# A change to a kernel

A Trainium2 kernel in raw Bass. Each change is traced through the code before it is run; then its result is given, and at the end why.

## The inputs

From the reference program:

~~~python
kernel_name = 'mk_sandwich_d1_jaxref_r4_8b3aa0'
~~~

The reference program's inputs, by name, type and shape:

~~~text
L0_attn_x: float32 [4, 1024, 256]
L0_attn_Wq: float32 [256, 256]
L0_attn_bq: float32 [256]
L0_attn_Wk: float32 [256, 256]
L0_attn_bk: float32 [256]
L0_attn_Wv: float32 [256, 256]
L0_attn_bv: float32 [256]
L0_attn_Wp: float32 [256, 256]
L0_attn_bp: float32 [256]
L0_ffn_w1_w: float32 [1024, 256]
L0_ffn_w1_s: float32 [1024]
L0_ffn_w2_w: float32 [1024, 256]
L0_ffn_w2_s: float32 [1024]
L0_ffn_h1_w: float32 [1024, 1024]
L0_ffn_h1_s: float32 [1024]
L0_ffn_h2_w: float32 [1024, 1024]
L0_ffn_h2_s: float32 [1024]
L0_ffn_w3_w: float32 [256, 1024]
L0_ffn_w3_s: float32 [256]
~~~

## The kernel

This version passes the check below. Parts that the changes do not touch are left out, as marked.

~~~python
from contextlib import ExitStack
from dataclasses import dataclass
import concourse.bass as bass
from concourse import mybir
F32 = mybir.dt.float32
F32R = mybir.dt.float32r
BF16 = mybir.dt.bfloat16
I32 = mybir.dt.int32
ACT = mybir.ActivationFunctionType
ALU = mybir.AluOpType
AX = mybir.AxisListType
P = 128
BATCH, SEQ, DIM = 4, 1024, 256
HEADS, HEAD_DIM = 16, 16
HIDDEN = 1024
TOKENS = BATCH * SEQ
BLK = 512
BLOCKS = TOKENS // BLK
TILES = BLK // P
CT = DIM // P
QK = 2 * CT
HT = HIDDEN // P
QUAD = 4
QUADS = BATCH * HEADS // QUAD
ST = SEQ // P
QROWS = QUAD * HEAD_DIM
VCOLS = HEAD_DIM + 1
VQUAD = QUAD * VCOLS
HALF = 64
# ... lines 30 to 34 left out
BATCH_BLOCKS = SEQ // BLK
# ... lines 36 to 67 left out
W_ALL = W3_AT + HT * DIM
LAYERS, HK, HM = 2, HT // 2, HIDDEN // 2
HB = BLK // 2
SUM_KINDS = ("S3", "S1", "S2", "S4")
SUM_UNITS = LAYERS * HK * len(SUM_KINDS)
STREAMED = ("S2", "S3", "S4")
# ... lines 74 to 104 left out
class TailInput:
    y: object
    sums: object
    x1: object
    zn: object
# ... lines 110 to 113 left out
    y_loaded: object
    inverted: object
    y_done: object
    x_loaded: object
@dataclass
class First:
    part: object
    v_aug: object
    v_stored: object
# ... lines 123 to 145 stand in the diff
    return st[hh * HALF + i * HEAD_DIM:hh * HALF + (i + 1) * HEAD_DIM, :, :].bitcast(F32)
def load_row(eng, qk_scr, st, z, i, hh, g, done, tokens=slice(0, SEQ)):
    rows = qk_scr[PART[z][i], z, bass.ds(g * QROWS, QROWS), tokens].rearrange("(j h d) t -> h d j t", h=2, d=HEAD_DIM)[hh]
    eng.dma_start(rows_of(st, hh, i)[:, :, tokens], rows).then_inc(done, 16)
def load_stacks(sp, qk_scr, q, k, g, done):
    for i in range(PARTS):
        for hh in range(2):
            load_row(sp, qk_scr, k, 1, i, hh, g, done)
            load_row(sp, qk_scr, q, 0, i, hh, g, done)
def load_v(sp, v_scr, quads, g, u):
    sp.dma_start(quads.v[u][:, :, :], v_scr[bass.ds(g * P, P), :, :]).then_inc(quads.loaded[u], 16)
def load_quad(sp, qk_scr, v_scr, quads, g, u):
    load_stacks(sp, qk_scr, quads.q[u], quads.k[u], g, quads.loaded[u])
    load_v(sp, v_scr, quads, g, u)
# ... lines 160 to 166 left out
def layer(nc, x, attn_w, attn_wT, attn_b, attn_b_rows, ffn_w, ffn_s, ffn_s3, out):
# ... lines 168 to 171 left out
    qk_scr = scratch("qk_scr", (2, 2, BATCH * DIM, SEQ), F32)
    v_scr = scratch("v_scr", (QUADS * P, ST, VQUAD), F32)
    m_scr = scratch("m_scr", (2, BATCH * HEADS, SEQ), F32)
    y_scr = scratch("y_scr", (QUADS * P, SEQ), F32)
    w_scr = scratch("w_scr", (P, W_ALL), F32)
    sum_scr = scratch("sum_scr", (LAYERS * len(STREAMED), P, HK * HM), F32)
    inv_scr = scratch("inv_scr", (HEADS, BLK), F32)
    with ExitStack() as keep, ExitStack() as until_ffn:
        def right(name, shape, dt):
            return until_ffn.enter_context(nc.sbuf_tensor(name, shape, dt, side="right"))
        def sb(name, shape, dt):
            return keep.enter_context(nc.sbuf_tensor(name, shape, dt))
# ... lines 184 to 198 left out
        quads = Quads(
# ... lines 200 to 208 left out
        with ExitStack() as until_w:
            first = First(
                part=[[until_w.enter_context(nc.sbuf_tensor(f"part{s}{u}", [P, QK, BLK], F32R)) for u in range(BATCH_BLOCKS)]
                      for s in range(2)],
                v_aug=[until_w.enter_context(nc.sbuf_tensor(f"v_aug{u}", [P, HEADS // QUAD, TILES, QUAD, VCOLS], F32))
# ... lines 214 to 217 left out
            spent = project(nc, x, attn_w, attn_wT, attn_b, attn_b_rows, ffn_s, ffn_s3, c, qk_scr, v_scr, m_scr, quads, first)
        W = sb("W", [P, W_ALL], F32R)
        tail_in = TailInput(
            y=sb("y", [P, CT, BLK], F32),
            sums=sb("sums", [P, CT, BLK], F32),
            x1=sb("x1_0", [P, TILES, DIM], F32),
            zn=sb("zn", [P, TILES, DIM], F32),
# ... lines 225 to 227 left out
            y_stored=[keep.enter_context(nc.semaphore(f"y_stored{u}")) for u in range(2)],
            y_loaded=keep.enter_context(nc.semaphore("y_loaded")),
            inverted=keep.enter_context(nc.semaphore("inverted")),
# ... lines 231 to 237 stand in the diff
def project(nc, x, attn_w, attn_wT, attn_b, attn_b_rows, ffn_s, ffn_s3, const, qk_scr, v_scr, m_scr, quads,
            first):
    signs, alpha, bias, ident, eps, gather = (const.signs, const.alpha, const.bias, const.ident, const.eps,
                                              const.gather)
    x_blk = x_by_block(x)
    qk_rows = qk_scr.rearrange("s z (b c p) t -> s b c p z t", p=P, c=CT)
    v_rows = v_scr.rearrange("(b q p) s n -> b q p s n", p=P, q=HEADS // QUAD)
    with ExitStack() as ctx:
        def sb(name, shape, dt):
            return ctx.enter_context(nc.sbuf_tensor(name, shape, dt))
        def sem(name):
            return ctx.enter_context(nc.semaphore(name))
        part, v_aug = first.part, first.v_aug
# ... lines 251 to 254 left out
        qk = [sb(f"qk{u}", [P, QK, BLK], F32) for u in range(BATCH_BLOCKS)]
# ... lines 256 to 339 left out
        def _(sp):
            def store(s, u, c, done):
                sp.dma_start(qk_rows[s, 0, c, :, :, u * BLK:(u + 1) * BLK],
                             part[s][u][:, 2 * c:2 * c + 2, :].bitcast(F32)).then_inc(done, 16)
            def load_first_v(u):
                sp.wait_ge(aug_done, u + 1)
                sp.dma_start(quads.v[0][:, TILES * u:TILES * (u + 1), :],
                             v_aug[u][:, 0, :, :, :].rearrange("p t j n -> p t (j n)")).then_inc(first.v_loaded, 16)
# ... lines 348 to 354 left out
            for i in range(2):
                sp.dma_start(const.bias_row[:, i, :], attn_b_rows[i].partition_broadcast(P)).then_inc(small_loaded, 16)
            sp.dma_start(const.out_row[:, :], ffn_s3.partition_broadcast(P)).then_inc(small_loaded, 16)
# ... lines 358 to 388 left out
        def _(dve):
# ... lines 390 to 398 left out
            def normalise(u):
                dve.wait_ge(std_done, u + 1)
                dve.reciprocal(rstd[:, :], std[:, :]).then_inc(rstd_done, 1)
                dve.wait_ge(rstd_done, u + 1)
                for t in range(TILES):
                    dve.tensor_scalar(x_norm[u][:, t, :], x_in[u][:, t, :], mean_var[:, t, 0:1],
                                      rstd[:, t:t + 1], ALU.subtract, ALU.mult).then_inc(norm_done, 1)
# ... lines 406 to 510 left out
        def _(act):
# ... lines 512 to 523 left out
            def high_of_qk(u, c):
                slots = slice(2 * c, 2 * c + 2)
                act.wait_ge(qk_copied, QK * u + 2 * c + 2)
                act.activation(part[0][u][:, slots, :], qk[u][:, slots, :], ACT.Copy).then_inc(high_by_act, 1)
# ... lines 528 to 553 left out
            act.activation(square[1][:, 2:4, :], qk[1][:, 2:4, :], ACT.Square).then_inc(squared_by_act, 1)
# ... lines 555 to 566 left out
        def _(pe):
# ... lines 568 to 624 left out
            sum_squares(1)
            pe.wait_ge(top_done, 1)
            pe.transpose(top_ps, top[:, :], ident[0:2 * HEADS, 0:2 * HEADS]).then_inc(top_turned, 1)
# ... lines 628 to 634 stand in the diff
    v_rows = v_scr.rearrange("(b q p) s n -> b q p s n", p=P, q=HEADS // QUAD)
    x_blk = x_by_block(x)
    q_st, k_st, v_st, loaded, stored = quads.q, quads.k, quads.v, quads.loaded, quads.stored
    m_loaded, shift, shift_stored = quads.m_loaded, quads.shift, quads.shift_stored
    signs, ident = const.signs, const.ident
    xb, x_hi, x_lo = tail_in.zn, tail_in.x2_hi, tail_in.x2_lo
    y_hi, y_lo, zn = x_hi, x_lo, tail_in.zn
    part_hi, part_lo = tail_in.y, tail_in.sums
    with ExitStack() as ctx:
        def sb(name, shape, dt):
            return ctx.enter_context(nc.sbuf_tensor(name, shape, dt))
        def sem(name):
            return ctx.enter_context(nc.semaphore(name))
# ... lines 648 to 661 left out
        ones = sb("pj_ones", [1, HEADS], F32)
        top = sb("pj_top", [2 * HEADS, 1], F32)
# ... lines 664 to 667 left out
        shift_col = sb("shift_col", [HEADS, 1], F32)
        row_bits = sb("row_bits", [P, 1], F32)
        top_bits = sb("top_bits", [1, 1], F32)
        probs = [sb(f"probs{i}", [P, 2, BLK], F32) for i in range(PROBS)]
# ... lines 672 to 677 stand in the diff
        y_ps = ctx.enter_context(nc.psum_tensor("y_ps", [P, BLK], F32))
        p_ps = ctx.enter_context(nc.psum_tensor("p_ps", [P, BLK], F32))
        turned_ps = p_ps[0:N, 0:P]
        norm_ps = p_ps[0:2 * HEADS, 0:GROUPS]
        top_ps = p_ps[0:1, 0:2 * HEADS]
        bound_ps = p_ps[0:HEADS, 0:1]
# ... lines 684 to 694 left out
        mx_loaded = [sem(f"mx_loaded{b}") for b in range(BATCH)]
        mx_scored = [sem(f"mx_scored{b}") for b in range(BATCH)]
        mx_reduced = [sem(f"mx_reduced{b}") for b in range(BATCH)]
        mx_turned = [sem(f"mx_turned{b}") for b in range(BATCH)]
        mx_split = [sem(f"mx_split{b}") for b in range(BATCH)]
        mx_stored = [sem(f"mx_stored{b}") for b in range(BATCH)]
# ... lines 701 to 730 left out
        bits_done = sem("bits_done")
        bits_turned = sem("bits_turned")
        proj_done = sem("at_proj_done")
# ... lines 734 to 740 stand in the diff
        LN_ALL = PROJECTED + 2
        def v_shaped(row, tiles):
            return row[:, 0, :].rearrange("p (q j d) -> p q j d", j=QUAD, d=HEAD_DIM).unsqueeze(2)\
                .to_broadcast([P, HEADS // QUAD, tiles, QUAD, HEAD_DIM])
# ... lines 745 to 753 stand in the diff
        def blocks_of(b):
            late = min(b - 1, 1)
            return ((0, BATCH_BLOCKS * (b - 1), FIRST_BLOCK[late]), (1, BATCH_BLOCKS * (b - 1) + 1, SECOND_BLOCK))
        @block.sync
        def _(sp):
            def load_shift(g, done):
                u = g % 2
                for hh in range(2):
                    at = hh * HALF + STACK
                    sp.dma_start(q_st[u][at:at + 2, :, :].bitcast(F32), m_scr[:, g * QUAD:(g + 1) * QUAD, :]
                                 .rearrange("s (j h) t -> h s j t", h=2)[hh]).then_inc(done, 16)
            def most_of_rows(b):
                g = b * QUADS_OF_BATCH
                if b == 0:
                    sp.wait_ge(stored, 16 * REST_STORES)
                    sp.wait_ge(first.v_stored, 16 * (BATCH_BLOCKS + 1))
# ... lines 770 to 781 left out
            def to_scratch(i):
                sp.dma_start(w_scr[:, i * W_CHUNK:(i + 1) * W_CHUNK],
                             ffn_w[:, i * W_CHUNK:(i + 1) * W_CHUNK]).then_inc(w_in_scr, 16)
            def load_w(i):
                sp.wait_ge(w_in_scr, 16 * (i + 1))
                sp.dma_start(W[:, i * W_CHUNK:(i + 1) * W_CHUNK].bitcast(F32),
                             w_scr[:, i * W_CHUNK:(i + 1) * W_CHUNK]).then_inc(w_loaded, 16)
# ... lines 789 to 795 left out
            def load_xb(n):
                if n:
                    sp.wait_ge(x_turned, CT * n)
                sp.dma_start(xb[:, :, :], x_blk[BATCH_BLOCKS + n]).then_inc(xb_loaded, 16)
# ... lines 800 to 805 left out
            def store_v(b, u, n):
                sp.wait_ge(v_biased, n + 1)
                sp.dma_start(v_rows[b, :, :, TILES * u:TILES * (u + 1), :].rearrange("q p s n -> p q (s n)"),
                             v_aug[:, :, :, :, :].rearrange("p q t j n -> p q (t j n)")).then_inc(v_stored, 16)
            def store_shift(b):
                sp.wait_ge(shift_done, b)
                sp.dma_start(m_scr[0, b * HEADS:(b + 1) * HEADS], shift[:, :].bitcast(F32)).then_inc(shift_stored, 16)
# ... lines 813 to 817 left out
            def load_first_quad(b):
# ... lines 819 to 821 left out
                for hh in range(2):
                    at = hh * HALF + STACK + 1
                    sp.dma_start(q_st[0][at:at + 1, :, :].bitcast(F32),
                                 m_scr[1:2, b * HEADS + hh * PAIRS:b * HEADS + (hh + 1) * PAIRS, :]).then_inc(m_loaded[0], 16)
            def projected(b, t):
                for u, n, at in blocks_of(b):
# ... lines 828 to 834 left out
                    if u == BATCH_BLOCKS - 1:
                        if t == at.qk[QK - 1] + 5:
                            load_first_quad(b)
                        if t == at.v[1] + 5:
                            sp.wait_ge(v_stored, 16 * BATCH_BLOCKS * b)
                            load_v(sp, v_scr, quads, b * QUADS_OF_BATCH, 0)
# ... lines 841 to 844 left out
            def store_sum(j):
                l, kt, kind = j // 16, j % 16 // 4, SUM_KINDS[j % 4]
                if kind == "S1":
                    dst = quarter_of_w(l, kt, 1, 0)
# ... lines 849 to 862 stand in the diff
            for u in range(BATCH_BLOCKS):
                sp.dma_start(v_rows[0, :, :, TILES * u:TILES * (u + 1), :].rearrange("q p s n -> p q (s n)"),
                             first.v_aug[u][:, :, :, :, :].rearrange("p q t j n -> p q (t j n)")).then_inc(first.v_stored, 16)
            sp.dma_start(m_scr[0, 0:HEADS], shift[:, :].bitcast(F32)).then_inc(shift_stored, 16)
            for s in range(2):
                for u in range(BATCH_BLOCKS):
                    sp.dma_start(qk_pairs[s, 0, 1, :, :, u * BLK:(u + 1) * BLK],
                                 first.part[s][u][:, 2:4, :].bitcast(F32)).then_inc(stored, 16)
            for b in range(BATCH):
                if b:
                    sp.wait_ge(flag_set, b)
                wide = sp.value_load(const.wide_range[:, b:b + 1], min_val=0, max_val=1)
                with sp.If(wide):
                    most_of_rows(b)
                if b == 0:
                    sp.wait_ge(first.v_stored, 16 * (BATCH_BLOCKS + 1))
# ... lines 879 to 882 left out
                for t in range(TURNS_OF_BATCH):
                    turn = b * TURNS_OF_BATCH + t
                    if turn > ST and turn % ST == LAG - 1:
# ... lines 886 to 888 left out
                        if n % BATCH_BLOCKS and g < QUADS and g % QUADS_OF_BATCH:
                            load_quad(sp, qk_scr, v_scr, quads, g, g % 2)
                            sp.wait_ge(shift_stored, 16 * (g // QUADS_OF_BATCH + 1))
                            load_shift(g, m_loaded[g % 2])
                    if b + 1 < BATCH:
# ... lines 894 to 896 left out
                    if t in AT_W:
                        if turn == AT_W[0]:
# ... lines 899 to 906 stand in the diff
                pool.wait_ge(var_done, TILES * (n + 1))
                pool.tensor_tensor(std[:, :], mean_var[:, :, 1], eps_row[:, :], ALU.add).then_inc(std_done, 1)
                pool.wait_ge(std_done, n + 1)
                pool.tensor_tensor(rstd[:, :], std[:, :], power[:, :], ALU.pow).then_inc(rstd_done, 1)
            def bias_v(n):
                pool.wait_ge(v_read, CT * (n + 1))
                pool.tensor_tensor(v_aug[:, :, :, :, 0:HEAD_DIM], v_aug[:, :, :, :, 0:HEAD_DIM],
                                   v_shaped(const.bias_row, TILES), ALU.add).then_inc(v_biased, 1)
# ... lines 915 to 917 left out
            pool.sem_clear(spent)
# ... lines 919 to 926 left out
            pool.memset(v_aug[:, :, :, :, HEAD_DIM:], 1.0).then_inc(set_done, 1)
# ... lines 928 to 937 left out
        def _(pe):
# ... lines 939 to 972 left out
            def pv(turn):
# ... lines 974 to 976 left out
                if turn == 0:
                    pe.wait_ge(first.v_loaded, 16 * BATCH_BLOCKS)
# ... lines 979 to 1062 left out
            def turn_x1(c):
                pe.wait_ge(norm_done, TILES * LN_ALL)
                if c:
                    pe.wait_ge(x_read, CT * PROJECTED + 1)
                for t in range(TILES):
                    i = pe.transpose(p_ps[:, t * P:(t + 1) * P], zn[:, t, c * P:(c + 1) * P], ident[:, :])
                i.then_inc(x_turned, 1)
# ... lines 1070 to 1108 left out
        def _(dve):
# ... lines 1110 to 1146 left out
            def ln_norm(n, dst, src):
                dve.wait_ge(rstd_done, n + 1)
                for t in range(TILES):
                    dve.tensor_scalar(dst[:, t, :], src[:, t, :], mean_var[:, t, 0:1], rstd[:, t:t + 1],
                                      ALU.subtract, ALU.mult).then_inc(norm_done, 1)
# ... lines 1152 to 1157 left out
            def split_qk(n, m):
                slot, k = m % 2, QK * n + m + 1
                dve.wait_ge(qk_done, k)
                dve.tensor_scalar(qk[slot][:, :], p_ps[:, :], const.alpha[:, m:m + 1], const.bias[:, m:m + 1],
                                  ALU.mult, ALU.add).then_inc(qk_read, 1)
# ... lines 1163 to 1165 left out
                dve.tensor_copy(part_hi[:, slot, :].bitcast(F32R), qk[slot][:, :]).then_inc(hi_done, 1)
# ... lines 1167 to 1178 left out
            def scale_v(n, i):
# ... lines 1180 to 1186 left out
                dve.tensor_tensor(v_aug[:, :, i * per_bank:(i + 1) * per_bank, :, 0:HEAD_DIM],
                                  tokens_ps.rearrange("p t (q j d) -> p q t j d", j=QUAD, d=HEAD_DIM),
                                  v_shaped(const.alpha_row, per_bank), ALU.mult).then_inc(v_read, 1)
# ... lines 1190 to 1197 left out
            def flag(b):
# ... lines 1199 to 1204 left out
                dve.tensor_scalar(product[:, :], top_qk[:, 0:1], top_qk[:, 1:2], NORMS_MARGIN, ALU.mult,
                                  ALU.mult).then_inc(product_done, 1)
# ... lines 1207 to 1209 left out
            def fill_shift(b):
# ... lines 1211 to 1215 left out
                dve.tensor_copy(shift[:, :], shift_col[:, :].to_broadcast([HEADS, SEQ])).then_inc(shift_done, 1)
            def projected(b, t):
                for u, n, at in blocks_of(b):
# ... lines 1219 to 1230 left out
                    if t == at.sums:
# ... lines 1232 to 1238 left out
                if b + 1 < BATCH:
                    if t == TURNS_OF_BATCH + EARLY:
                        block_stats(BATCH_BLOCKS * b)
                    if t == TURNS_OF_BATCH + LATE:
                        ln_norm(BATCH_BLOCKS * b, xb, xb)
            def sum_of_weights(j):
# ... lines 1245 to 1252 stand in the diff
                else:
                    dve.wait_ge(v_stored, 16 * PROJECTED)
                if kind == "S3":
                    dve.tensor_tensor(dst, a11, a21, ALU.subtract).then_inc(sum_made, 1)
                elif kind == "S1":
                    dve.tensor_tensor(dst, a21, a22, ALU.add).then_inc(sum_made, 1)
                elif kind == "S2":
                    dve.tensor_tensor(dst, prior, a11, ALU.subtract).then_inc(sum_made, 1)
                else:
                    dve.tensor_tensor(dst, a12, prior, ALU.subtract).then_inc(sum_made, 1)
                dve.wait_ge(sum_made, j + 1)
                dve.wait_ge(low_bits_done, 4 * (QUADS - len(AT_W) + sum(c < SUM_TURNS[j] for c in AT_CHECK)))
                bits = low_bits[:, 0:HM]
                dve.tensor_scalar(bits, dst.bitcast(I32), LOW_BITS, None, ALU.bitwise_and).then_inc(sum_checked, 1)
                dve.wait_ge(sum_checked, 2 * j + 1)
                dve.tensor_reduce(w_bits[:, 2 * QUADS + j:2 * QUADS + j + 1], bits, AX.X, ALU.max).then_inc(sum_checked, 1)
            def prepared(t):
# ... lines 1270 to 1277 stand in the diff
                    dve.wait_ge(tail_in.y_done, 1)
                    dve.tensor_copy(y_hi[:, :, :], tail_in.y[:, :, :]).then_inc(x1_steps, 1)
# ... lines 1280 to 1283 left out
                if t in (36, 38):
                    i, per_bank = (t - 36) // 2, TILES // CT
                    dve.wait_ge(proj_done, i + 1)
                    dve.tensor_tensor(zn[:, i * per_bank:(i + 1) * per_bank, :], tokens_ps,
                                      row_by_tile(const.alpha_row[:, 1, :], per_bank), ALU.mult).then_inc(x1_steps, 1)
                if t == 39:
                    dve.wait_ge(x1_steps, Z_SCALED + 1)
                    dve.tensor_tensor(zn[:, :, :], zn[:, :, :], row_by_tile(const.bias_row[:, 1, :], TILES),
# ... lines 1292 to 1309 left out
                if t == 62:
                    dve.wait_ge(low_bits_done, 4 * QUADS)
                    dve.wait_ge(sum_checked, 2 * SUM_UNITS)
# ... lines 1313 to 1341 left out
def tail_ffn(nc, x, y_scr, sum_scr, inv_scr, const, W, tail_in, out):
    scales, ident, eps = const.scales, const.ident, const.eps
    y, x_loaded, y_done = tail_in.y, tail_in.x_loaded, tail_in.y_done
    x_blk = x_by_block(x)
    o_blk = x_by_block(out)
    with ExitStack() as ctx:
        def sb(name, shape, dt):
            return ctx.enter_context(nc.sbuf_tensor(name, shape, dt))
        def sem(name):
            return ctx.enter_context(nc.semaphore(name))
        x1 = [tail_in.x1, sb("x1_1", [P, TILES, DIM], F32)]
        zn, x2_hi, x2_lo = tail_in.zn, tail_in.x2_hi, tail_in.x2_lo
# ... lines 1354 to 1356 left out
        op_hi = [sb(f"op_hi{r}", [P, 2, BLK], F32R) for r in range(RING)]
        op_lo = [sb(f"op_lo{r}", [P, 2, BLK], F32R) for r in range(RING)]
# ... lines 1359 to 1365 stand in the diff
        std = [sb(f"ln_std{n}", [P, TILES], F32) for n in KINDS]
        rstd = [sb(f"ln_rstd{n}", [P, TILES], F32) for n in KINDS]
        neg_mean = [sb(f"ln_neg_mean{n}", [P, TILES], F32) for n in KINDS]
# ... lines 1369 to 1372 left out
        bank = [ctx.enter_context(nc.psum_tensor(f"ffn_ps{a}", [P, BLK], F32)) for a in range(6)]
        side = ctx.enter_context(nc.psum_tensor("side_ps", [P, CT, BLK], F32))
        side_t = side[:, :, :].rearrange("p a (t c) -> p (a t) c", c=DIM)
        BANKS_X, BANKS_Y, BANKS_Z = (0, 1), (2, 3), (4, 5)
        BANK_ORDER = BANKS_X + BANKS_Z + BANKS_Y
        def row_by_tile(row, tiles):
            return row.unsqueeze(1).to_broadcast([P, tiles, DIM])
# ... lines 1380 to 1386 left out
        z_norm = sem("z_norm")
        x1_done = sem("x1_done")
        x1_norm = sem("x1_norm")
# ... lines 1390 to 1392 left out
        few_loaded = sem("few_loaded")
        few_inverted = sem("few_inverted")
        inv_stored = sem("inv_stored")
# ... lines 1396 to 1420 left out
        NP = len(PRODUCTS)
        K_C11, K_C11_END, K_Z, K_U2, K_U3, K_C21, K_C12 = range(NP)
        PRODUCT_BANKS = (BANKS_X, BANKS_Y, BANKS_Z, BANKS_X, BANKS_X, BANKS_X, BANKS_Z)
        Q11, Q12, Q21, Q22 = range(4)
# ... lines 1425 to 1460 left out
        def _(pool):
            def rstd_of(n, count):
                pool.wait_ge(ln_var_done[n], TILES * count)
                pool.tensor_tensor(std[n][:, :], mean_var[n][:, :, 1], eps_row[:, :], ALU.add).then_inc(ln_std_done[n], 1)
                pool.tensor_tensor(neg_mean[n][:, :], mean_var[n][:, :, 0], minus[:, :], ALU.mult).then_inc(ln_std_done[n], 1)
# ... lines 1466 to 1468 left out
                pool.tensor_tensor(shift[n][:, :], neg_mean[n][:, :], rstd[n][:, :], ALU.mult).then_inc(ln_shift_done[n], 1)
            def step(i, u, ahead):
                if not is_zero(i):
                    rstd_of(OUT, i)
                if ahead:
                    rstd_of(Z, i + 1)
                    rstd_of(X1, i + 1)
# ... lines 1476 to 1481 left out
        def _(sp):
            def stream(i, n):
                l, k = n // 3, (K_U2, K_U3, K_C12)[n % 3]
                old_l, old_k = (n - 2) % 6 // 3, (K_U2, K_U3, K_C12)[(n - 2) % 3]
                old_i = i if n >= 2 else i - 1
                if not (isinstance(old_i, int) and old_i < 0):
                    sp.wait_ge(tile_done, tile_at(old_i, old_l, old_k, 1))
# ... lines 1489 to 1511 stand in the diff
            def step(i, u, ahead):
                stream(i, 0)
# ... lines 1514 to 1520 stand in the diff
                if ahead:
                    sp.dma_start(x1[1 - u][:, :, :], x_blk[i + 1]).then_inc(x_loaded[1 - u], 16)
# ... lines 1523 to 1530 left out
        def _(pe):
# ... lines 1532 to 1541 left out
            def turn_x1(i):
                pe.wait_ge(x1_norm, TILES * (i + 1))
                for a in range(TILES):
                    for c in range(CT):
                        mm = pe.transpose(side[:, c, a * P:(a + 1) * P], zn[:, a, c * P:(c + 1) * P], ident[:, :])
                mm.then_inc(x2T_done, 1)
            def wait_first_bank(i, t):
# ... lines 1549 to 1553 left out
                elif not is_zero(i):
                    if t < 2:
                        pe.wait_ge(gelu_done, gelu_at(i - 1, 1, Q21, t))
                    elif t < 4:
                        pe.wait_ge(added, added_at(i - 1, 1, Q12, t - 2))
                    else:
                        pe.wait_ge(o_scaled, CT * (i - 1) + t - 4 + 1)
            def first_tile(i, t):
                wait_first_bank(i, t)
                n, w_at = t // 2, (W1_AT, W2_AT)[t % 2]
                dst = bank[BANK_ORDER[t % 6]][:, :]
# ... lines 1565 to 1569 left out
            def wait_product_bank(i, l, k, h):
# ... lines 1571 to 1584 left out
                elif k == K_Z:
                    if l:
                        pe.wait_ge(added, added_at(i, 0, Q12, h))
# ... lines 1588 to 1608 left out
            def product(i, l, k):
# ... lines 1610 to 1614 left out
                for h in range(2):
                    wait_product_bank(i, l, k, h)
                    dst = bank[PRODUCT_BANKS[k][h]]
# ... lines 1618 to 1627 left out
            def out_part(i, dst, r, s, a, first, last):
# ... lines 1629 to 1631 left out
                tokens = slice(s % 2 * HB + a * P, s % 2 * HB + (a + 1) * P)
# ... lines 1633 to 1636 left out
            def out_tiles(i, j):
                pe.wait_ge(added, added_at(i, 1, Q11, j))
                dst = bank[BANKS_Y[j]]
# ... lines 1640 to 1662 left out
            def step(i, u, ahead):
                if not is_zero(i):
                    pe.wait_ge(x2_lo_done, i)
                for t in range(2 * HT):
# ... lines 1667 to 1679 stand in the diff
                    last_tiles(i, 1)
            exact = pe.value_load(tail_in.all_exact[:, :], min_val=0, max_val=1)
            with pe.If(exact):
# ... lines 1683 to 1688 left out
        def _(act):
# ... lines 1690 to 1697 left out
            def wait_operand(i, o):
# ... lines 1699 to 1702 left out
                if k in (K_Z, K_U2, K_U3, K_C21):
                    act.wait_ge(t_made, made_at(i, l, k - K_Z + 1))
# ... lines 1705 to 1731 left out
            def copy_z(i, l, h):
                act.wait_ge(tile_done, tile_at(i, l, K_Z, h))
                act.activation(feed[1 - l][:, Q22, h, :], bank[BANKS_Z[h]][:, :], ACT.Copy).then_inc(copied, 1)
            def copy_u2(i, l, h):
                act.wait_ge(tile_done, tile_at(i, l, K_U2, h))
                act.activation(feed[1 - l][:, Q12, h, :], bank[BANKS_X[h]][:, :], ACT.Copy).then_inc(copied, 1)
            def gelu(i, l, q, h):
                dst = feed[1 - l][:, q, h, :]
                if q == Q21:
                    act.wait_ge(tile_done, tile_at(i, l, K_C21, h))
                    src = bank[BANKS_X[h]][:, :]
                else:
                    act.wait_ge(added, added_at(i, l, q, h))
                    src = dst
                for a in range(2):
                    at = (SH1_AT, SH2_AT)[l] + HK * (q // 2) + 2 * h + a
                    cols = slice(a * HB, (a + 1) * HB)
                    g = act.activation(dst[:, cols], src[:, cols], ACT.Gelu, scale=scales[:, at:at + 1])
                g.then_inc(gelu_done, 1)
            def normalise(n, count, dst, src, done):
                act.wait_ge(ln_shift_done[n], count)
                for a in range(TILES):
                    act.activation(dst[:, a, :], src[:, a, :], ACT.Identity, bias=shift[n][:, a:a + 1],
                                   scale=rstd[n][:, a:a + 1]).then_inc(done, 1)
            def high_of_y(i):
                act.wait_ge(y_done, i + 2)
                act.activation(y_hi[:, :, :], y[:, :, :], ACT.Copy).then_inc(y_hi_done, 1)
            def high_of_x1(i):
                act.wait_ge(x2T_done, i + 1)
                act.activation(x2_hi[:, :, :], side[:, :, :], ACT.Copy).then_inc(x2_hi_done, 1)
            def step(i, u, ahead):
# ... lines 1763 to 1785 left out
                gelu(i, 0, Q22, 0)
                high(i, 7)
                gelu(i, 0, Q22, 1)
                gelu(i, 0, Q21, 0)
                gelu(i, 0, Q21, 1)
                high(i, 8)
                gelu(i, 0, Q12, 0)
                gelu(i, 0, Q12, 1)
                high(i, 9)
# ... lines 1795 to 1800 stand in the diff
                copy_z(i, 1, 0)
                copy_z(i, 1, 1)
                high(i, 12)
                copy_u2(i, 1, 0)
# ... lines 1805 to 1825 stand in the diff
                act.activation(std[OUT][:, a:a + 1], mean_var[OUT][:, a, 1:2], ACT.Sqrt, bias=eps[:, :]).then_inc(last_std_done, 1)
        @block.vector
        def _(dve):
            def stats_of(n, src, tiles):
                for a in tiles:
                    dve.bn_stats(stats[n][:, a, :], src[:, a, :]).then_inc(ln_stats_done[n], 1)
            def mean_var_of(n, count):
                dve.wait_ge(ln_stats_done[n], TILES * count)
                dve.sem_inc(ln_stats_seen, 1)
                for a in range(TILES):
                    dve.bn_aggr(mean_var[n][:, a, :], stats[n][:, a, :]).then_inc(ln_var_done[n], 1)
            def prod(i, n):
# ... lines 1838 to 1842 left out
                dst = feed[0][:, 2 * half:2 * half + 2, n % HK // 2, n % 2 * HB:(n % 2 + 1) * HB]
                dve.scalar_tensor_tensor(dst, bank[BANK_ORDER[(2 * n + 1) % 6]][:, :].rearrange("p (j t) -> p j t", j=2),
                                         scales[:, S2_AT + n:S2_AT + n + 1],
                                         gate[n % 2][:, :].rearrange("p (j t) -> p j t", j=2),
                                         ALU.mult, ALU.mult).then_inc(prod_done, 1)
            def low(i, o):
                dve.wait_ge(op_hi_done, OPS * i + o + 1)
                dve.tensor_tensor(op_lo[o % RING][:, :, :], operand(o), op_hi[o % RING][:, :, :].bitcast(F32), ALU.subtract)\
                    .then_inc(op_lo_done, 1)
            def make_t(i, l, n):
                b11, b12, b21, b22 = (feed[l][:, q, :, :] for q in range(4))
                if n == 1:
                    if l:
                        dve.wait_ge(gelu_done, gelu_at(i, 0, Q12, 1))
# ... lines 1857 to 1860 left out
                elif n == 2:
# ... lines 1862 to 1865 left out
                    dve.wait_ge(op_lo_done, op_at(i, l, K_Z))
# ... lines 1867 to 1874 left out
            def add_c11(i, l, h):
                dst = feed[1 - l][:, Q11, h, :]
                dve.wait_ge(copied, copied_at(i, l, 0, h))
                dve.wait_ge(tile_done, tile_at(i, l, K_C11_END, h))
                dve.tensor_tensor(dst, bank[BANKS_Y[h]][:, :], dst, ALU.add).then_inc(added, 1)
            def add_c22(i, l, h):
                dst = feed[1 - l][:, Q22, h, :]
                dve.wait_ge(copied, copied_at(i, l, 1, h))
                dve.wait_ge(tile_done, tile_at(i, l, K_U3, h))
                dve.tensor_tensor(dst, bank[BANKS_X[h]][:, :], dst, ALU.add).then_inc(added, 1)
            def add_c12(i, l, h):
                dst = feed[1 - l][:, Q12, h, :]
                dve.wait_ge(copied, copied_at(i, l, 2, h))
                dve.wait_ge(tile_done, tile_at(i, l, K_C12, h))
                dve.tensor_tensor(dst, bank[BANKS_Z[h]][:, :], dst, ALU.add).then_inc(added, 1)
# ... lines 1890 to 1898 stand in the diff
            def scale_z(i):
                dve.wait_ge(proj_done, i + 1)
                if not is_zero(i):
                    dve.wait_ge(x2T_done, i)
                dve.tensor_tensor(zn[:, :, :], side_t, row_by_tile(const.alpha_row[:, 1, :], TILES), ALU.mult)\
                    .then_inc(z_scaled, 1)
            def bias_z(i):
                dve.wait_ge(z_scaled, i + 1)
                dve.tensor_tensor(zn[:, :, :], zn[:, :, :], row_by_tile(const.bias_row[:, 1, :], TILES), ALU.add)\
                    .then_inc(z_done, 1)
            def add_x(i, u, b):
                dve.wait_ge(z_norm, TILES * (i + 1))
                dve.wait_ge(x_loaded[u], 16 * (b + 1))
                dve.tensor_tensor(x1[u][:, :, :], x1[u][:, :, :], zn[:, :, :], ALU.add).then_inc(x1_done, 1)
            def low_of_x1(i):
                dve.wait_ge(x2_hi_done, i + 1)
                dve.tensor_tensor(x2_lo[:, :, :], side[:, :, :], x2_hi[:, :, :].bitcast(F32), ALU.subtract)\
                    .then_inc(x2_lo_done, 1)
            def scale_out(i):
                if not is_zero(i):
                    dve.wait_ge(o_stored, 16 * i)
                for m in range(CT):
                    dve.wait_ge(tile_done, NT * i + OUT_AT + m + 1)
                    tiles = slice(m * (TILES // CT), (m + 1) * (TILES // CT))
                    dve.tensor_tensor(o_sb[:, tiles, :], bank[BANKS_Y[m]][:, :].rearrange("p (t c) -> p t c", c=DIM),
                                      row_by_tile(const.out_row[:, :], TILES // CT), ALU.mult).then_inc(o_scaled, 1)
            def add_out(f, u):
                dve.wait_ge(o_norm, TILES * (f + 1))
                dve.tensor_tensor(o_sb[:, :, :], o_sb[:, :, :], x1[u][:, :, :], ALU.add).then_inc(o_done, 1)
            def last_out(f, u):
                dve.wait_ge(o_stored, 16 * f)
                def head(a):
                    dve.wait_ge(tile_done, NT * f + OUT_AT + a + 1)
                    dve.tensor_tensor(o_sb[:, a, :], last_ps(a), const.out_row[:, :], ALU.mult).then_inc(o_scaled, 1)
# ... lines 1933 to 1936 left out
                def rest(a):
                    dve.wait_ge(last_std_done, a + 1)
                    dve.reciprocal(rstd[OUT][:, a:a + 1], std[OUT][:, a:a + 1]).then_inc(last_rstd_done, 1)
                    dve.wait_ge(last_rstd_done, a + 1)
                    dve.tensor_scalar(o_sb[:, a, :], o_sb[:, a, :], mean_var[OUT][:, a, 0:1], rstd[OUT][:, a:a + 1],
                                      ALU.subtract, ALU.mult).then_inc(o_norm, 1)
                    dve.wait_ge(o_norm, TILES * f + a + 1)
                    dve.tensor_tensor(o_sb[:, a, :], o_sb[:, a, :], x1[u][:, a, :], ALU.add).then_inc(o_done, 1)
# ... lines 1945 to 1949 left out
            def step(i, u, ahead):
# ... lines 1951 to 1956 left out
                if behind:
                    stats_of(OUT, o_sb, (2, 3))
                prod(i, 2)
                if behind:
                    mean_var_of(OUT, i)
                prod(i, 3)
                if ahead:
# ... lines 1964 to 1966 left out
                low(i, 0)
                prod(i, 6)
                make_t(i, 0, 1)
                prod(i, 7)
                low(i, 1)
# ... lines 1972 to 1986 stand in the diff
                low(i, 6)
# ... lines 1988 to 2004 stand in the diff
                make_t(i, 1, 3)
                low(i, 10)
                add_c11(i, 1, 0)
# ... lines 2008 to 2031 stand in the diff
def kernel(L0_attn_x, L0_attn_Wq, L0_attn_bq, L0_attn_Wk, L0_attn_bk, L0_attn_Wv, L0_attn_bv, L0_attn_Wp,
           L0_attn_bp, L0_ffn_w1_w, L0_ffn_w1_s, L0_ffn_w2_w, L0_ffn_w2_s, L0_ffn_h1_w, L0_ffn_h1_s,
# ... lines 2034 to 2061 left out
~~~

## The check

Each version is built for the chip and then run in the instruction-level simulator with its race detector on. The run must end, and the outputs must be finite and agree with the reference within bounds. A version can fail by a data race, a semaphore race, a deadlock, NaN or inf, wrong values, a read of memory that it has not written, or a refusal by the build. The simulator fills memory that was never written with NaN and refuses most reads of bytes that still belong to an earlier tile.

## Change 1, to the kernel above

~~~diff
--- before.py
+++ after.py
@@ -123,23 +123,26 @@
     v_loaded: object
 def x_by_block(x):
     return x.rearrange("b (h t p) c -> (b h) p t c", p=P, t=TILES)
+def load_few_sums(sp, y_scr, few_sums, b, u, done):
+    y_blk = y_scr.rearrange("(b c a d) t -> b c a d t", b=BATCH, c=CT, d=2 * HEAD_DIM)
+    for c in range(CT):
+        few = y_blk[b, c, :, HEAD_DIM, u * BLK:(u + 1) * BLK].rearrange("a (s f) -> a s f", s=HEAD_DIM // 2)
+        sp.dma_start(few_sums[c * HALF:(c + 1) * HALF, :], few).then_inc(done, 16)
 def load_tail_y(sp, y_scr, tail_in, b, u):
     y_blk = y_scr.rearrange("(b c a d) t -> b c a d t", b=BATCH, c=CT, d=2 * HEAD_DIM)
-    tokens = slice(u * BLK, (u + 1) * BLK)
     for c in range(CT):
-        sp.dma_start(tail_in.y[:, c, :], y_blk[b, c, :, 0:HEAD_DIM, tokens]).then_inc(tail_in.y_loaded, 16)
-        sp.dma_start(tail_in.sums[:, c, :], y_blk[b, c, :, HEAD_DIM:HEAD_DIM + 1, tokens]
-                     .to_broadcast([P // HEAD_DIM, HEAD_DIM, BLK])).then_inc(tail_in.y_loaded, 16)
+        sp.dma_start(tail_in.y[:, c, :], y_blk[b, c, :, 0:HEAD_DIM, u * BLK:(u + 1) * BLK]).then_inc(tail_in.y_loaded, 16)
+def store_inverses(sp, inv_scr, few_sums, done):
+    sp.dma_start(inv_scr.rearrange("h (s f) -> (h s) f", s=HEAD_DIM // 2), few_sums).then_inc(done, 16)
+def spread_inverses(sp, inv_scr, tail_in):
+    for c in range(CT):
+        heads = HEADS // CT
+        sp.dma_start(tail_in.sums[:, c, :], inv_scr[c * heads:(c + 1) * heads, :].unsqueeze(1)
+                     .to_broadcast([heads, HEAD_DIM, BLK])).then_inc(tail_in.y_loaded, 16)
 TAIL_LOADS = 2 * CT
-INVERT_PARTS = 4
-def invert_sums(dve, tail_in, t, part):
-    if part == 0:
-        dve.wait_ge(tail_in.y_loaded, 16 * TAIL_LOADS * (t + 1))
-    n = CT * BLK // INVERT_PARTS
-    sums = tail_in.sums[:, :, :].rearrange("p c t -> p (c t)")[:, part * n:(part + 1) * n]
-    dve.reciprocal(sums, sums).then_inc(tail_in.inverted, 1)
+FEW = HEADS * BLK // P
 def divide_y(dve, tail_in, t):
-    dve.wait_ge(tail_in.inverted, INVERT_PARTS * (t + 1))
+    dve.wait_ge(tail_in.y_loaded, 16 * TAIL_LOADS * (t + 1))
     dve.tensor_tensor(tail_in.y[:, :, :], tail_in.y[:, :, :], tail_in.sums[:, :, :], ALU.mult)\
         .then_inc(tail_in.y_done, 1)
 def rows_of(st, hh, i):
@@ -231,7 +234,7 @@
             y_done=keep.enter_context(nc.semaphore("y_done")),
             x_loaded=[keep.enter_context(nc.semaphore(f"xr_loaded{u}")) for u in range(2)],
         )
-        attention(nc, c, qk_scr, v_scr, m_scr, y_scr, ffn_w, w_scr, sum_scr, W, quads, first, x, tail_in, spent)
+        attention(nc, c, qk_scr, v_scr, m_scr, y_scr, ffn_w, w_scr, sum_scr, W, quads, first, x, tail_in, inv_scr, spent)
         until_ffn.close()
         tail_ffn(nc, x, y_scr, sum_scr, inv_scr, c, W, tail_in, out)
 REST_STORES = 2 * BATCH_BLOCKS
@@ -628,7 +631,7 @@
             pe.wait_ge(root_done, 1)
             pe.matmul(bound_ps, ones[:, :], bound[:, :], start=True, stop=True).then_inc(bound_spread, 1)
     return range(x_loaded[0].num, lo_first_stored.num + 1)
-def attention(nc, const, qk_scr, v_scr, m_scr, y_scr, ffn_w, w_scr, sum_scr, W, quads, first, x, tail_in, spent):
+def attention(nc, const, qk_scr, v_scr, m_scr, y_scr, ffn_w, w_scr, sum_scr, W, quads, first, x, tail_in, inv_scr, spent):
     m_rows = m_scr.rearrange("s h (i p) -> (h i) s p", p=P)
     qk_rows = qk_scr.rearrange("s z (b c p) t -> s z b c p t", p=P, c=CT)
     qk_pairs = qk_scr.rearrange("s z (b c p) t -> s b c p z t", p=P, c=CT)
@@ -672,6 +675,7 @@
         y_sb = [sb(f"y_sb{u}", [P, BLK], F32) for u in range(2)]
         qk = [sb(f"pj_qk{u}", [P, BLK], F32) for u in range(2)]
         group_top = sb("pj_group_top", [P, GROUPS], F32)
+        few_sums = group_top[:, 0:FEW]
         square = sb("pj_square", [P, QK, GROUPS], BF16)
         v_aug = sb("pj_v_aug", [P, HEADS // QUAD, TILES, QUAD, VCOLS], F32)
         s_ps = [ctx.enter_context(nc.psum_tensor(f"s_ps{i}", [P, 2, BLK], F32)) for i in range(3)]
@@ -734,7 +738,9 @@
         x1_steps = sem("at_x1_steps")
         sum_made = sem("sum_made")
         sum_checked = sem("sum_checked")
-        sum_stored = [sem(f"sum_stored{i}") for i in range(2)]
+        sum_stored = [sem(f"sum_stored{i}") for i in range(3)]
+        few_loaded = sem("at_few_loaded")
+        inv_stored = sem("at_inv_stored")
         Y_HI, Y_LO, Z_SCALED, Z_BIASED, Z_ADDED = 1, 2, 3, 5, 6
         block = ctx.enter_context(nc.Block())
         PROJECTED = BATCH_BLOCKS * (BATCH - 1)
@@ -745,9 +751,17 @@
         def row_by_tile(row, tiles):
             return row.unsqueeze(1).to_broadcast([P, tiles, DIM])
         def sum_at(j):
-            if j % 4 < 2:
-                return qk[j % 4][:, :]
-            return v_aug[:, :, :, :, :].rearrange("p q t j n -> p (q t j n)")[:, (j % 4 - 2) * HM:(j % 4 - 1) * HM]
+            n = j % 6 if j < SUM_UNITS // 2 else j % 4
+            if n < 2:
+                return qk[n][:, :]
+            if n < 4:
+                return v_aug[:, :, :, :, :].rearrange("p q t j n -> p (q t j n)")[:, (n - 2) * HM:(n - 1) * HM]
+            return xb[:, :, :].rearrange("p t c -> p (t c)")[:, (n - 4) * HM:(n - 3) * HM]
+        def wait_sum_stores(eng, pairs):
+            for r in range(3):
+                n = len(range(r, pairs, 3))
+                if n:
+                    eng.wait_ge(sum_stored[r], 32 * n)
         def quarter_of_w(l, kt, m, k):
             at = H_AT[l] + (k * HK + kt) * HIDDEN + m * HM
             return W[:, at:at + HM].bitcast(F32)
@@ -849,14 +863,20 @@
                 else:
                     dst = sum_scr[len(STREAMED) * l + STREAMED.index(kind), :, kt * HM:(kt + 1) * HM]
                 sp.wait_ge(sum_made, j + 1)
-                sp.dma_start(dst, sum_at(j)).then_inc(sum_stored[j // 2 % 2], 16)
+                sp.dma_start(dst, sum_at(j)).then_inc(sum_stored[j // 2 % 3], 16)
             def prepared(t):
                 if t in SUM_TURNS:
                     store_sum(SUM_TURNS.index(t))
                 if t == 11:
                     for i in range(2):
                         sp.wait_ge(part_stored[i], 16 * 2 * (QK // 2) * PROJECTED)
+                    load_few_sums(sp, y_scr, few_sums, 0, 0, few_loaded)
                     load_tail_y(sp, y_scr, tail_in, 0, 0)
+                if t == 24:
+                    sp.wait_ge(tail_in.inverted, 1)
+                    store_inverses(sp, inv_scr, few_sums, inv_stored)
+                    sp.wait_ge(inv_stored, 16)
+                    spread_inverses(sp, inv_scr, tail_in)
                 if t == 26:
                     sp.dma_start(tail_in.x1[:, :, :], x_blk[0]).then_inc(tail_in.x_loaded[0], 16)
             load_xb(0)
@@ -899,8 +919,7 @@
                             sp.wait_ge(stored, 16 * REST_STORES)
                         load_w(len(AT_W) * b + AT_W.index(t))
             store_y(HALVES - 1)
-            for pair in range(2):
-                sp.wait_ge(sum_stored[pair], 16 * SUM_UNITS // 2)
+            wait_sum_stores(sp, SUM_UNITS // 2)
         @block.gpsimd
         def _(pool):
             def ln_rstd(n):
@@ -1245,8 +1264,7 @@
                 l, kt, kind = j // 16, j % 16 // 4, SUM_KINDS[j % 4]
                 a11, a12, a21, a22 = (quarter_of_w(l, kt, m, k) for m, k in ((0, 0), (0, 1), (1, 0), (1, 1)))
                 dst, prior = sum_at(j), sum_at(j - 1)
-                if j >= 4:
-                    dve.wait_ge(sum_stored[j // 2 % 2], 32 * (j // 4))
+                wait_sum_stores(dve, j // 2 - (3 if j < SUM_UNITS // 2 else 2))
                 if j:
                     dve.wait_ge(sum_made, j)
                     dve.wait_ge(sum_checked, 2 * j)
@@ -1270,8 +1288,9 @@
                 n = PROJECTED
                 if t in SUM_TURNS:
                     sum_of_weights(SUM_TURNS.index(t))
-                if t in (24, 26, 28, 30):
-                    invert_sums(dve, tail_in, 0, (t - 24) // 2)
+                if t == 22:
+                    dve.wait_ge(few_loaded, 16 * CT)
+                    dve.reciprocal(few_sums, few_sums).then_inc(tail_in.inverted, 1)
                 if t == 32:
                     divide_y(dve, tail_in, 0)
                 if t == 33:
@@ -1359,7 +1378,7 @@
         sums = [sb(f"sums_of_w{u}", [P, HK, HM], F32R) for u in range(2)]
         gate = [sb(f"gate{a}", [P, BLK], F32) for a in range(2)]
         o_sb = sb("o_sb", [P, TILES, DIM], F32)
-        few_sums = sb("few_sums", [P, HEADS * BLK // P], F32)
+        few_sums = sb("few_sums", [P, FEW], F32)
         KINDS = OUT, Z, X1 = range(3)
         stats = [sb(f"ln_stats{n}", [P, TILES, 6], F32) for n in KINDS]
         mean_var = [sb(f"ln_mean_var{n}", [P, TILES, 2], F32) for n in KINDS]
@@ -1489,23 +1508,15 @@
                 sp.dma_start(sums[n % 2][:, :, :].rearrange("p k m -> p (k m)").bitcast(F32), sum_scr[n])\
                     .then_inc(sums_loaded[n % 2], 16)
             def load_y(i, b, u):
-                y_blk = y_scr.rearrange("(b c a d) t -> b c a d t", b=BATCH, c=CT, d=2 * HEAD_DIM)
-                tokens = slice(u * BLK, (u + 1) * BLK)
                 if not is_zero(i):
                     sp.wait_ge(y_lo_done, i)
-                for c in range(CT):
-                    few = y_blk[b, c, :, HEAD_DIM, tokens].rearrange("a (s f) -> a s f", s=HEAD_DIM // 2)
-                    sp.dma_start(few_sums[c * HALF:(c + 1) * HALF, :], few).then_inc(few_loaded, 16)
-                for c in range(CT):
-                    sp.dma_start(y[:, c, :], y_blk[b, c, :, 0:HEAD_DIM, tokens]).then_inc(tail_in.y_loaded, 16)
-            def spread_inverses(i):
+                load_few_sums(sp, y_scr, few_sums[:, :], b, u, few_loaded)
+                load_tail_y(sp, y_scr, tail_in, b, u)
+            def load_inverses(i):
                 sp.wait_ge(few_inverted, i + 1)
-                sp.dma_start(inv_scr.rearrange("h (s f) -> (h s) f", s=HEAD_DIM // 2), few_sums[:, :]).then_inc(inv_stored, 16)
+                store_inverses(sp, inv_scr, few_sums[:, :], inv_stored)
                 sp.wait_ge(inv_stored, 16 * (i + 1))
-                for c in range(CT):
-                    heads = HEADS // CT
-                    sp.dma_start(tail_in.sums[:, c, :], inv_scr[c * heads:(c + 1) * heads, :].unsqueeze(1)
-                                 .to_broadcast([heads, HEAD_DIM, BLK])).then_inc(tail_in.y_loaded, 16)
+                spread_inverses(sp, inv_scr, tail_in)
             def store(f):
                 sp.wait_ge(o_done, f + 1)
                 sp.dma_start(o_blk[f], o_sb[:, :, :]).then_inc(o_stored, 16)
@@ -1514,7 +1525,7 @@
                 stream(i, 1)
                 if ahead:
                     load_y(i, *ahead)
-                    spread_inverses(i)
+                    load_inverses(i)
                 stream(i, 2)
                 if not is_zero(i):
                     store(i - 1)
@@ -1667,13 +1678,14 @@
                     first_tile(i, t)
                 for k in range(NP):
                     product(i, 0, k)
-                    if ahead and k == K_U2:
+                    if ahead and k == K_Z:
                         project_y(i)
                 for k in range(NP):
                     product(i, 1, k)
+                    if ahead and k == K_C21:
+                        turn_x1(i)
                 if ahead:
                     out_tiles(i, 0)
-                    turn_x1(i)
                     out_tiles(i, 1)
                 else:
                     last_tiles(i, 0)
@@ -1795,6 +1807,8 @@
                 copy_c11(i, 1, 0)
                 copy_c11(i, 1, 1)
                 high(i, 10)
+                if ahead:
+                    normalise(Z, i + 1, zn, zn, z_norm)
                 gelu(i, 1, Q11, 0)
                 gelu(i, 1, Q11, 1)
                 high(i, 11)
@@ -1805,21 +1819,19 @@
                 copy_u2(i, 1, 1)
                 high(i, 13)
                 if ahead:
-                    normalise(Z, i + 1, zn, zn, z_norm)
+                    normalise(X1, i + 1, zn, x1[1 - u], x1_norm)
                 gelu(i, 1, Q22, 0)
                 gelu(i, 1, Q22, 1)
                 high(i, 14)
                 gelu(i, 1, Q21, 0)
                 gelu(i, 1, Q21, 1)
                 high(i, 15)
+                gelu(i, 1, Q12, 0)
                 if ahead:
-                    normalise(X1, i + 1, zn, x1[1 - u], x1_norm)
-                gelu(i, 1, Q12, 0)
+                    high_of_x1(i)
                 gelu(i, 1, Q12, 1)
                 high(i, 16)
                 high(i, 17)
-                if ahead:
-                    high_of_x1(i)
             blocks(step)
             for a in range(TILES):
                 act.wait_ge(ln_var_done[OUT], TILES * (BLOCKS - 1) + a + 1)
@@ -1890,9 +1902,6 @@
             def invert_few(i):
                 dve.wait_ge(few_loaded, 16 * CT * (i + 1))
                 dve.reciprocal(few_sums[:, :], few_sums[:, :]).then_inc(few_inverted, 1)
-            def divide(i):
-                dve.wait_ge(tail_in.y_loaded, 16 * TAIL_LOADS * (i + 2))
-                dve.tensor_tensor(y[:, :, :], y[:, :, :], tail_in.sums[:, :, :], ALU.mult).then_inc(y_done, 1)
             def low_of_y(i):
                 dve.wait_ge(y_hi_done, i + 1)
                 dve.tensor_tensor(y_lo[:, :, :], y[:, :, :], y_hi[:, :, :].bitcast(F32), ALU.subtract).then_inc(y_lo_done, 1)
@@ -1972,15 +1981,17 @@
                 low(i, 2)
                 make_t(i, 0, 2)
                 if ahead:
-                    divide(i)
+                    divide_y(dve, tail_in, i + 1)
                 make_t(i, 0, 3)
+                low(i, 3)
+                if ahead:
+                    low_of_y(i)
                 add_c11(i, 0, 0)
-                low(i, 3)
                 add_c11(i, 0, 1)
                 make_t(i, 0, 4)
                 low(i, 4)
                 if ahead:
-                    low_of_y(i)
+                    scale_z(i)
                 low(i, 5)
                 if behind:
                     add_out(i - 1, 1 - u)
@@ -1988,17 +1999,16 @@
                 add_c22(i, 0, 0)
                 add_c22(i, 0, 1)
                 if ahead:
-                    scale_z(i)
+                    bias_z(i)
                 low(i, 7)
                 if ahead:
-                    bias_z(i)
                     dve.wait_ge(z_done, i + 1)
                     stats_of(Z, zn, range(TILES))
                 add_c12(i, 0, 0)
                 low(i, 8)
-                add_c12(i, 0, 1)
                 if ahead:
                     mean_var_of(Z, i + 1)
+                add_c12(i, 0, 1)
                 make_t(i, 1, 1)
                 low(i, 9)
                 make_t(i, 1, 2)
@@ -2008,24 +2018,25 @@
                 add_c11(i, 1, 1)
                 make_t(i, 1, 4)
                 low(i, 11)
+                if ahead:
+                    add_x(i, 1 - u, ahead[0])
                 low(i, 12)
+                if ahead:
+                    dve.wait_ge(x1_done, i + 1)
+                    stats_of(X1, x1[1 - u], range(TILES))
+                    mean_var_of(X1, i + 1)
                 low(i, 13)
                 add_c22(i, 1, 0)
                 add_c22(i, 1, 1)
-                if ahead:
-                    add_x(i, 1 - u, ahead[0])
-                    dve.wait_ge(x1_done, i + 1)
-                    stats_of(X1, x1[1 - u], range(TILES))
                 low(i, 14)
-                if ahead:
-                    mean_var_of(X1, i + 1)
                 add_c12(i, 1, 0)
                 low(i, 15)
+                if ahead:
+                    low_of_x1(i)
                 add_c12(i, 1, 1)
                 low(i, 16)
                 low(i, 17)
                 if ahead:
-                    low_of_x1(i)
                     scale_out(i)
             blocks(step)
             last_out(BLOCKS - 1, (BLOCKS - 1) % 2)
~~~

### Trace

1. The hunks, in order.
 - Helpers: `load_few_sums`, `store_inverses` and `spread_inverses` become shared. `load_tail_y` loads only `y`, and `divide_y` waits `y_loaded` at 64·(t+1). `invert_sums` goes, and `FEW` is 16·512/128 = 64.
 - `attention` takes `inv_scr`. `few_sums` is a view of `group_top`.
 - `sum_stored` grows to 3 semaphores; `at_few_loaded` and `at_inv_stored` are new.
 - `sum_at` has six slots for j < 16 (two in `qk`, two in `v_aug`, two in `xb`) and four after that. `wait_sum_stores` is new.
 - SP: `store_sum` increments `sum_stored[j // 2 % 3]`. Few-sum loads come at t = 11, the inverse round trip at t = 24, and a new closing wait.
 - DVE: `sum_of_weights` has a new wait before reuse, and the reciprocal moves to t = 22.
 - Tail: `load_y`/`load_inverses` use the helpers. PE moves `project_y` and `turn_x1`; ACT moves `normalise` and `high_of_x1`; DVE moves the matching steps.

2. Helper counts. `load_tail_y` issues CT = 2 DMAs and `spread_inverses` issues 2, so each block adds 4·16 = 64 to `y_loaded`, and `TAIL_LOADS = 2 * CT` gives the same 64. Block 0 (t = 0) waits 64. In step i, `divide_y(dve, tail_in, i + 1)` waits 64·(i+2), the value in the removed `divide`, and it increments the same `y_done`. This closes.

3. Few sums in attention. Each `few` DMA fills 64 partitions by 64 elements (8 heads × 8 pieces, 64 each), and two fill 128. The reciprocal waits `few_loaded` at 16·2. The store waits `inverted` at 1, and the spread waits `inv_stored` at 16, so each read follows its write. Is `group_top` still in use at t = 11? The batch loop waits `flag_set` for b = 3 before that; the exact last reader is in lines left out. Nothing printed contradicts it.

4. Slots of the sums. SUM_UNITS = 2·4·4 = 32, and pair p = j // 2. For j < 16 the slot of pair p is p % 3: p = 0, 3, 6 use `qk`; p = 1, 4, 7 use `v_aug`; p = 2, 5 use `xb`. From j = 16 the slot is p % 2: p = 8 is `qk`, p = 9 is `v_aug`. `sum_stored[p % 3]` gains 16 for each of the pair's two stores.

5. What does the new wait cover? `wait_sum_stores(eng, pairs)` waits, per r, `32 * len(range(r, pairs, 3))`, so it covers pairs 0 to pairs−1. The caller is `wait_sum_stores(dve, j // 2 - (3 if j < SUM_UNITS // 2 else 2))`.
 - j = 0, 2, 4: pairs is −3, −2, −1; no wait, and none is needed for a first use.
 - j = 6 (p = 3): pairs = 0; all three ranges are empty, so no wait. The slot is 6 % 6 = 0, `qk[0]`, which j = 0 wrote and which SP stores with `sp.dma_start(dst, sum_at(j))`. Pair 0 had to be covered, which needs pairs = 1.
 - j = 8 (p = 4): pairs = 1; pair 0 is covered, but the slot is that of pair 1.
 - j = 16 (p = 8): pairs = 6; pairs 0 to 5 are covered, but `qk` was last used by pair 6 (j = 12, 13).
 - j = 30 (p = 15): pairs = 13; pairs 0 to 12 are covered, but the slot was last used by pair 13.
 The removed wait at j = 4 was `sum_stored[0] >= 32`, which did cover pair 0. The new count is one pair short at every reuse.

6. Can another wait order the store of j = 0 before the write of j = 6? Apart from `v_stored` at j = 0, the remaining waits of `sum_of_weights` are on `sum_made`, `sum_checked` and `low_bits_done`. The first two are increments of DVE itself; the third concerns low-bit checks, not the store. `sum_made` at 1 only starts the store and says nothing of its end. SP waits on `sum_stored` only in the closing `wait_sum_stores(sp, SUM_UNITS // 2)`, after all turns, so no relay through SP exists in the printed lines. DVE's `few_loaded` wait concerns later DMAs of SP. The Trainium skill's DMA page says completion is not FIFO per issuing engine and that the ordering available is the completion semaphore. So DVE's write of `qk[0]` at j = 6 is unordered with the DMA's read of it.

7. A second effect. At j = 8 the wait is `sum_stored[0] >= 32`. Pair 3 (j = 6, 7) also increments semaphore 0, and its stores can already be in flight because j = 6 did not wait. If no wait in the left-out lines covers pair 0, increments from j = 6 can then stand in for one of pair 0's. The DMA page warns of two DMAs in flight sharing one semaphore. This would then be a semaphore race, but it needs j = 8, one pair after the data race at j = 6.

8. `xb` as a slot: at j = 4 DVE writes `xb`, which is `zn`. PE's transposes of the last projected block read it earlier. j = 0 waits `v_stored` at 16·PROJECTED, and that store follows `v_biased` and `v_read`, so the block has been through PE. This closes. The turn of pair 5 relative to `zn` at t = 36 depends on `SUM_TURNS`, left out.

9. Tail order. `turn_x1(i)` now follows K_C21 and waits `x1_norm`. ACT issues that normalise after high 13, and DVE's statistics for it follow low 12, so no later operand is needed. `high_of_x1` follows gelu Q12 half 0, which needs `add_c12(i, 1, 0)`; DVE issues that before `low_of_x1`. No cycle shows. `scale_z` waits `proj_done`, and `project_y` now follows K_Z of layer 0 and needs `low_of_y`, which is placed after low 3. Part of PE's waits is left out; nothing printed closes a loop.

10. Weighing. The reuse count in `sum_of_weights` is one pair short from j = 6 on, with no alternative ordering in the printed code. The earliest fault is DVE's overwrite of `qk[0]` against the DMA store of the first sum. The possible semaphore mixing at j = 8 comes after it. Values may well survive if the stores finish quickly, but the accesses remain unordered. The forecast is a data race on the weight-sum buffers.

Verdict before the run: it fails with a data race (chance of passing: 5 in 100).

### Result

The version failed with a data race.

~~~text
RaceCondition: Single-core race (core 0)
WRITE(pj_qk0) without proper synchronization with prior op READ(pj_qk0) that updates sum_stored0 to 16, but this WRITE only waited on sum_stored0 >= 0. The prior op is SDMA packets on HWDGE queue of SP (qSPDynamicHW) engines 0,1,2,3,4,5,6,7,8,9,10,11,12,13,14,15 (#357 on engine 0).
Prior Instruction I-1256 :  SP DMACopy wait:S[sum_made]>=1 out=[dt.float32@sum_scr_set+262144:[[2048, 128], [1, 512]]] in=[dt.float32@pj_qk0_set:[[512, 128], [1, 512]]] queue=qSPDynamicHW mode=Copy oob_is_err=True cce_op=AluOpType.bypass single_packet=False ant_dge_precooked=True  update:S[sum_stored0]+=16
Current Instruction I-8473 : DVE TensorTensor wait:S[sum_checked]>=12 out=[dt.float32@pj_qk0_set:[[512, 128], [1, 512]]] in=[dt.float32@zn_set+512:[[1024, 128], [1, 512]], dt.float32@W_set+1024:[[22528, 128], [1, 512]]] op=AluOpType.subtract  update:S[sum_made]++1
~~~

## Trying a fix

Step 5 found this. In the message, I-1256 is the store of j = 0 from `qk[0]`; I-8473, waiting `sum_checked` at 12, is j = 6. Its argument of 0 gives the reported `sum_stored0 >= 0`. Subtracting 2 and 1 covers the slot's last pair.

~~~diff
--- before.py
+++ after.py
@@ -1265,5 +1265,5 @@
                 a11, a12, a21, a22 = (quarter_of_w(l, kt, m, k) for m, k in ((0, 0), (0, 1), (1, 0), (1, 1)))
                 dst, prior = sum_at(j), sum_at(j - 1)
-                wait_sum_stores(dve, j // 2 - (3 if j < SUM_UNITS // 2 else 2))
+                wait_sum_stores(dve, j // 2 - (2 if j < SUM_UNITS // 2 else 1))
                 if j:
                     dve.wait_ge(sum_made, j)
~~~

Pair p now waits for pairs 0 to p-3 while j < 16, and 0 to p-2 afterwards, including the switch at p = 8. Each semaphore's previous pair is counted before its next pair is written, so mixed increments go too. No wait needs a store of its own pair. The main risk is a hidden fault where `xb` passes from pair 5 to `zn` at t = 36, since `SUM_TURNS` is left out. A pass is likely. Chance of passing: 90 in 100.

The patched version passed the check.

The run confirms both counts, including the switch at j = 16, under the simulator's race detector; the patched version was not run on a chip. The patch cures the fault: DVE waits for the stores that last read its slot, and the three-semaphore ring stays. It gives up no part of the change, and no other printed place has the slip. The forecast's risk at `zn` rested on the left-out `SUM_TURNS`; the run showed no fault there.

## Why change 1 failed

A compute engine may overwrite a buffer that a DMA reads only when the write is ordered after that DMA has finished reading it. The Trainium skill's DMA page names the completion semaphore as the ordering a kernel author has. A chip has the same unordered overwrite and could store wrong sums; whether it does depends on timing, and the failing version was not run on a chip. Before the change, `dve.wait_ge(sum_stored[j // 2 % 2], 32 * (j // 4))` protected the reuse from j = 4.

The trace in hindsight. The forecast was right. Step 5 decided it, by finding pairs = 0 at j = 6, and step 6 ruled out another ordering in the printed lines.

Step 7's possible mixed increments at j = 8 are not named by the message. The patched version orders them: j = 6 waits `sum_stored[0]` at 32 before pair 3 is made, so pair 3's increments come after those of pair 0.

Steps 3, 8 and 9 rested partly on left-out lines: the last reader of `group_top`, `SUM_TURNS` and some PE waits. The patched version keeps those parts, so its pass shows no simulator fault there.

To carry over. When a change alters the number of buffers in a ring or the count that its wait covers, work out the first reuse and the trip where the ring changes length, and check that the count includes the slot's last user.
